# A change to a kernel

A Trainium2 kernel in raw Bass. Each change is traced through the code before it is run; then its result is given, and at the end why.

## The inputs

The reference program's inputs, by name, type and shape:

~~~text
dense_ctx: float32 [1024, 16]
ids: int32 [1024, 32]
tbl_0: float32 [1250, 64]
tbl_1: float32 [12500, 64]
tbl_2: float32 [12500, 64]
tbl_3: float32 [1250, 64]
tbl_4: float32 [125000, 64]
tbl_5: float32 [1250, 64]
tbl_6: float32 [1000, 64]
tbl_7: float32 [12500, 64]
tbl_8: float32 [12500, 64]
tbl_9: float32 [1250, 64]
tbl_10: float32 [12500, 64]
tbl_11: float32 [1250, 64]
tbl_12: float32 [125000, 64]
tbl_13: float32 [125000, 64]
tbl_14: float32 [1000, 64]
tbl_15: float32 [1000, 64]
tbl_16: float32 [12500, 64]
tbl_17: float32 [1000, 64]
tbl_18: float32 [12500, 64]
tbl_19: float32 [1000, 64]
tbl_20: float32 [12500, 64]
tbl_21: float32 [1000, 64]
tbl_22: float32 [1250, 64]
tbl_23: float32 [1000, 64]
tbl_24: float32 [1250, 64]
tbl_25: float32 [1250, 64]
tbl_26: float32 [1000, 64]
tbl_27: float32 [1000, 64]
tbl_28: float32 [1250, 64]
tbl_29: float32 [1000, 64]
tbl_30: float32 [1000, 64]
tbl_31: float32 [1000, 64]
W_top1: float32 [512, 512]
b_top1: float32 [512]
W_top2: float32 [512, 256]
b_top2: float32 [256]
W_top3: float32 [256, 1]
L0_rec_kernel: float32 [64, 496, 64]
~~~

## The kernel

This version passes the check below.

~~~python
import numpy as np
import concourse.bass as bass
from concourse import mybir
from contextlib import ExitStack
BATCH, FIELDS, EMBED, DENSE = 1024, 32, 64, 16
PAIRS = FIELDS * (FIELDS - 1) // 2
HID1, HID2 = 512, 256
P = 128
TILES = FIELDS // 2
SIZE = 256
BLOCKS = BATCH // SIZE
SUBS = SIZE // P
K_ORDER = []
for tile in range(TILES):
    K_ORDER += [((tile, s), (tile, s + 1)) for s in range(0, tile - 1, 2)]
    if tile % 4 == 3:
        K_ORDER.append(((tile - 2, tile - 3), (tile, tile - 1)))
    if tile % 8 == 7:
        K_ORDER.append((tile, None))
NK = len(K_ORDER)
WIDE = (6, 7, 8, 9, 10, 11, 12, 13)
IN_PASSES = [((tile, 0), (tile, 1)) for tile in range(2, TILES)] + [((tile, 2), (tile, 3)) for tile in WIDE]
DOUBLES = [double for double in K_ORDER if double not in IN_PASSES]
ND = len(DOUBLES)
QUADS = ND // 2
SLOTS = 16
ZGROUPS, ZROWS = 2, 4
PASSES = [(tile,) if tile in WIDE else (tile, tile + 1) for tile in range(2, TILES) if tile in WIDE or tile % 2 == 0]
NP = len(PASSES) * SUBS
SUMS = 16
SIDE_ROWS = 2 * (QUADS - SLOTS)
assert NK == 62 and ND == 40 and QUADS == 20 and NP == 22 and len(WIDE) == 8 and 2 * SIDE_ROWS + 16 == 32
def k_of(d):
    return K_ORDER.index(DOUBLES[d])
def self_tile(tile, bank, half, side):
    return tile - 7 + 4 * side + 2 * bank + half
def z_row(d, bank, half, side):
    q, first = divmod(d, 2)
    column_tile = 32 * (2 * first + bank)
    return (side, column_tile + 2 * q + half) if q < SLOTS else (2, column_tile + SIDE_ROWS * side + 2 * (q - SLOTS) + half)
def pass_row(tile, bank, field):
    return 16 * (tile // 2 - 1) + 8 * bank + 4 * (tile % 2) + field
def wide_row(tile, bank, field):
    column_tile, half = divmod(WIDE.index(tile), 2)
    return 32 * column_tile + 2 * SIDE_ROWS + 8 * half + 4 * bank + field - 4
NW = len(WIDE) * SUBS
def tile_of(d):
    return DOUBLES[d][0] if DOUBLES[d][1] is None else DOUBLES[d][1][0]
def pass_of(j):
    return PASSES[j // SUBS], j % SUBS
def by_scalar(j):
    return pass_of(j)[0][0] in WIDE
def wide_passes(k):
    return k // NP * NW + sum(by_scalar(j) for j in range(k % NP))
URING, PRING, CRING, RING, LANES = 3, 8, 3, 5, 8
BURST = 4
RATE = (5, 7)
def quads_behind(n):
    return range(max(0, n // 2 - 3), n // 2 - 1) if n % BURST == BURST - 1 else range(0)
LOOKED_UP = BLOCKS * TILES
SMALL, CHUNKS = 1000, 8
PART = SMALL // CHUNKS
SPLIT = ((0, 112), (112, PART))
FIELD_AT = list(range(FIELDS))
for here, there in ((4, 14), (5, 15), (7, 17), (8, 19), (9, 21)):
    FIELD_AT[here], FIELD_AT[there] = there, here
FRONT = (2, 3, 0, 1, 4)
BY_PRODUCT = tuple(m for m, tile in enumerate(FRONT) if tile >= 2)
PRODUCTS, FIRST_SMALL = len(BY_PRODUCT), 4
def tile_at(m):
    b, tile = divmod(m, TILES)
    return b, FRONT[tile] if b == 0 and tile < len(FRONT) else tile
IN_Z_PS = BY_PRODUCT[1:]
def copied_first(m):
    return max([n + 1 for n in range(m) if (n in IN_Z_PS) == (m in IN_Z_PS)], default=0) if m < len(FRONT) else m
def rows_needed(b, tile):
    return b * TILES + max(FRONT.index(t) if b == 0 and t in FRONT else t for t in range(tile + 1)) + 1
def lane_count(m):
    return 32 * SUBS * (m // LANES + (m % LANES not in BY_PRODUCT))
IN_TURN = [m for m in range(LOOKED_UP) if tile_at(m)[1] >= 4 and m not in BY_PRODUCT]
def tiles_in_front(m):
    place = IN_TURN.index(m) if m in IN_TURN else 0
    return max(0, m - LANES + 1, IN_TURN[place - RING] + 1 if place >= RING else 0)
AHEAD = 30
def pieces_in_front(m):
    return max(0, (4 * m - AHEAD) * (ND + NP) // (4 * TILES))
K_FIRST = [min(d for d, double in enumerate(K_ORDER) if (double[1] or double)[0] == tile) for tile in range(2, TILES)] + [NK]
K_AFTER_TILE = [max(0, tile - 3) for tile in range(2, TILES)]
START, GATHER, LANDING = 3.2, 1.25, 2.35
PIECE, QUAD, TURN, TRANSPOSE, COPY, FOLD, FILL, PRODUCT, COMPARE = 0.87, 0.87, 0.17, 0.33, 0.55, 0.5, 0.23, 3.5, 4.8
class Plan:
    def __init__(self):
        self.order, self.before, self.behind, self.quads, self.sums, self.folded = [], [], [], [], [], []
        self.fill = [0] * LOOKED_UP
        self.now, self.copied, self.issued, self.there, self.done, self.here = 5.6, 0, START, [], [], []
        self.open, self.passes, self.summed, self.folds, self.doubles, self.through, self.marks = [], 0, [], 0, 0, [0], [(0, 0, 0)]
        while self.doubles < BLOCKS * ND:
            self.step()
        while self.open:
            self.add_sums(SUMS, 0)
        if self.folds < BLOCKS:
            self.folded[-1] = self.folds
            self.folds += 1
    def landed(self, m):
        while len(self.there) <= m:
            n = len(self.there)
            if n in BY_PRODUCT:
                self.there.append(6.0 + COMPARE * (tile_at(n)[1] - 1) - PRODUCT)
                continue
            self.issued = max(self.issued, self.done[tiles_in_front(n) - 1] if tiles_in_front(n) else 0, self.through[pieces_in_front(n)]) + 2 * SUBS * GATHER
            self.there.append(self.issued - GATHER + LANDING)
        return self.there[m]
    def count(self):
        m = len(self.done)
        return 2 if m >= TILES and m % 2 == 0 else 1
    def next_there(self):
        return self.landed(len(self.done) + self.count() - 1)
    def left(self):
        n = self.doubles
        while n < BLOCKS * ND and rows_needed(n // ND, tile_of(n % ND)) <= len(self.done):
            n += 1
        return n - self.doubles
    def pass_there(self):
        b, j = divmod(self.passes, NP)
        return b < BLOCKS and len(self.open) < CRING and rows_needed(b, pass_of(j)[0][-1]) <= len(self.done)
    def transpose(self, into):
        m, count = len(self.done), self.count()
        if self.next_there() > self.now:
            if m < len(FRONT) and m not in BY_PRODUCT:
                self.fill[m] = int(0.8 * (self.next_there() - self.now) / FILL)
            self.now = self.next_there()
        into.append((m, count))
        if m in BY_PRODUCT:
            self.now = max(self.now + PRODUCT, 6.0 + COMPARE * (tile_at(m)[1] - 1))
        else:
            self.now += TURN + TRANSPOSE * count
        self.done += [self.now] * count
        self.copied = self.now + COPY
    def step(self):
        left, more = self.left(), len(self.done) < LOOKED_UP
        if more and (left == 0 or left == 1 and len(self.done) < TILES):
            if self.next_there() > self.now and self.pass_there():
                self.add_pass()
                return
            self.transpose(self.here)
            if left == 0:
                if self.left() and self.pass_there():
                    self.add_pass()
                if len(self.done) < TILES or not self.left():
                    return
        self.add_double()
    def append(self, what):
        self.order.append(what)
        self.before.append(self.here)
        self.here = []
        self.behind.append([])
        self.quads.append(range(0))
        self.sums.append([])
        self.folded.append(None)
        self.now += PIECE
        self.through.append(self.now + PIECE)
        self.mark()
        self.add_sums(RATE[len(self.open) == CRING or self.doubles >= (BLOCKS - 1) * ND], 2)
    def mark(self, quads=0):
        self.marks.append((self.now, len(self.order), quads or self.marks[-1][2]))
    def in_front(self, m, part):
        first, last = (next(mark[0] for mark in self.marks if mark[1] == n * (ND + NP)) for n in (1, BLOCKS))
        due = first + (last - first) / (4 * (LOOKED_UP - TILES)) * (4 * (m - TILES) - AHEAD + part)
        return max(mark for mark in self.marks if mark[0] <= max(0, due))
    def add_double(self):
        n = self.doubles
        b, d = divmod(n, ND)
        if self.left() and rows_needed(b, tile_of(d)) == len(self.done):
            self.now = max(self.now, self.copied)
        self.append((b, d, None))
        self.doubles += 1
        if n % BURST == BURST - 1:
            if self.pass_there():
                self.add_pass()
            if self.pass_there() and len(self.open) < 2:
                self.add_pass()
            if len(self.done) < LOOKED_UP and self.next_there() <= self.now - 1.5:
                self.transpose(self.behind[-1])
            self.quads[-1] = quads_behind(n)
            self.now += TURN
            for quad in self.quads[-1]:
                self.now += QUAD
                self.mark(quad + 1)
            self.now += TURN
            if self.summed and len(self.order) > self.summed[0] + 3:
                self.summed.pop(0)
                self.folded[-1] = self.folds
                self.folds += 1
                self.now += FOLD
    def add_pass(self):
        b, j = divmod(self.passes, NP)
        self.append((b, None, j))
        if by_scalar(j):
            self.open.append([len(self.order) - 1, b, j, 0])
        elif j == NP - 1:
            self.summed.append(len(self.order))
        self.passes += 1
    def add_sums(self, count, distance):
        while count > 0 and self.open and self.open[0][0] <= len(self.order) - 1 - distance:
            n, b, j, first = self.open[0]
            end = min(SUMS, first + count)
            count -= end - first
            self.sums[-1].append((b, j, first, end))
            self.open[0][3] = end
            if end == SUMS:
                self.open.pop(0)
PLAN = Plan()
AT = {what: n for n, what in enumerate(PLAN.order)}
PIECES = len(PLAN.order)
SELFS = [(b, d) for b, d, _ in PLAN.order if d is not None and DOUBLES[d][1] is None]
BACK_AT = AT[0, None, PASSES.index(WIDE[0:1]) * SUBS] - 3
assert PIECES == len(AT) == BLOCKS * (ND + NP) and PLAN.folds == BLOCKS
def tower(nc, ids, first_ids, tables, kern, dense, w1, b1, w2, b2, w3, out):
    f32, f32r, u32 = mybir.dt.float32, mybir.dt.float32r, mybir.dt.uint32
    ALU, ACT = mybir.AluOpType, mybir.ActivationFunctionType
    with ExitStack() as ctx:
        def sb(name, shape, dt=f32):
            return ctx.enter_context(nc.sbuf_tensor(name, shape, dt))
        def pb(name, shape):
            return ctx.enter_context(nc.psum_tensor(name, shape, f32))
        def sem(name):
            return ctx.enter_context(nc.semaphore(name))
        k_sb = sb("k_sb", [P, NK, 2, P])
        rows = sb("rows", [P, TILES, BATCH])
        nat = sb("nat", [P, RING, SUBS, P])
        nat03 = sb("nat03", [P, 2, SUBS, 4, P])
        prod = sb("prod", [P, PRING, 2, 2, SIZE])
        with nc.sbuf_tensor("id_row", [1, 2 * SIZE * PRODUCTS], f32r) as id_row, nc.sbuf_tensor("one_row", [1, PART], f32r) as one_row:
            pass
        pass_prod = sb("pass_prod", [P, CRING, 2, 2, SIZE])
        z_nat = sb("z_nat", [P, 2, SUBS, P])
        z_wide = sb("z_wide", [P, SUBS, P])
        zT = sb("zT", [P, ZROWS, BATCH])
        by_self = sb("by_self", [P, 2, 2, SIZE])
        w3_sb = sb("w3_sb", [P, HID2 // P])
        b1_sb = sb("b1_sb", [P, HID1 // P])
        b2_sb = sb("b2_sb", [P, HID2 // P])
        ids_sb = sb("ids_sb", [P, BATCH // P * FIELDS], u32)
        ident = sb("ident", [P, P])
        sel = sb("sel", [P, 62])
        w1_sb, w2_sb = rows[:, :, 0:P], rows[:, 0:HID1 * HID2 // P // P, P:2 * P]
        def cols_of(b):
            return slice(b * SIZE, (b + 1) * SIZE)
        k_flat = k_sb.rearrange("p d s n -> p (d s n)")
        small = [rows[0:PART, n, 2 * SIZE:] for n in range(4)]
        ones = [rows[0:PART, 4 + n, 2 * SIZE:] for n in range(12)] + [zT[0:PART, n, 2 * SIZE:] for n in range(4)]
        for t in range(2, PRODUCTS):
            spare = k_flat[0:PART, (NK - 20 * (t - 1)) * 2 * P:(NK - 20 * (t - 2)) * 2 * P].rearrange("p (x n) -> p x n", n=2 * SIZE)
            small += [spare[:, CHUNKS + h] for h in range(2)]
            ones += [spare[:, c] for c in range(CHUNKS)]
        small = [table.rearrange("p (c n) -> p c n", c=CHUNKS) for table in small]
        one_line = prod.rearrange("p r b s n -> p (r b s n)")[0:1]
        y_sb, row_number = prod[:, PRING - 1, 1, 1], nat03[:, 1, SUBS - 1, 3, 0:CHUNKS]
        small_ids = one_line[:, 0:2 * SIZE * PRODUCTS].bitcast(u32)
        id_numbers = prod.rearrange("p r b s n -> p (r b s n)")[0:PART, 20 * SIZE:20 * SIZE + 2 * SIZE * PRODUCTS].rearrange("p (t n) -> p t n", t=PRODUCTS)
        one_line = one_line[:, 8 * SIZE:8 * SIZE + PART]
        def h1T(g, cols):
            return k_flat[:, g * BATCH + cols.start:g * BATCH + cols.stop]
        def h2T(g, cols):
            return k_flat[:, (4 + g) * BATCH + cols.start:(4 + g) * BATCH + cols.stop]
        u_ps = pb("u_ps", [P, URING, 2, 2, SIZE])
        t_ps = pb("t_ps", [P, 2, SUBS, P])
        z_ps = pb("z_ps", [P, 2, SIZE])
        id_ps = [u_ps[0:PART, URING - 1, n].rearrange("p h n -> p (h n)") for n in range(2)]
        u_flat = u_ps.rearrange("p r h s n -> p (r h) (s n)")
        def h_ps(n):
            return u_flat[:, n % 6, :]
        ids_in, ident_zero, ident_ready = sem("ids_in"), sem("ident_zero"), sem("ident_ready")
        row_number_ready, ones_ready = sem("row_number_ready"), sem("ones_ready")
        small_ids_in, small_table_in = sem("small_ids_in"), [sem(f"small_table_in{t}") for t in range(PRODUCTS)]
        one_line_ready, one_row_ready, ids_copied, id_row_ready, ids_spread = sem("one_line_ready"), sem("one_row_ready"), sem("ids_copied"), sem("id_row_ready"), sem("ids_spread")
        sel_zero, sel_ready = sem("sel_zero"), sem("sel_ready")
        gathered = [sem(f"gathered{s}") for s in range(LANES)]
        transposed, rows_ready, by_self_in = sem("transposed"), sem("rows_ready"), sem("by_self_in")
        k_in = [sem(f"k_in{n}") for n in range(TILES)]
        u_ready, prod_ready, summed, z_out = sem("u_ready"), sem("prod_ready"), sem("summed"), sem("z_out")
        turned_back, nat_ready, wide_zero, pass_reduced = sem("turned_back"), sem("nat_ready"), sem("wide_zero"), sem("pass_reduced")
        z_zero, pass_summed, z_transposed, zT_out = sem("z_zero"), sem("pass_summed"), sem("z_transposed"), sem("zT_out")
        dense_in = [sem(f"dense_in{b}") for b in range(BLOCKS)]
        w1_in, w2_in, small_in = sem("w1_in"), sem("w2_in"), sem("small_in")
        h1_ps_ready, h1_ready, h2_ps_ready, h2_ready = sem("h1_ps_ready"), sem("h1_ready"), sem("h2_ps_ready"), sem("h2_ready")
        y_ps_ready, y_ready, stored = sem("y_ps_ready"), sem("y_ready"), sem("stored")
        def nat_of(m, s):
            b, tile = tile_at(m)
            return nat03[:, b % 2, s, tile, :] if tile < 4 else nat[:, IN_TURN.index(m) % RING, s, :]
        block_done = [max(AT[b, ND - 1, None], AT[b, None, NP - 1]) + 1 for b in range(BLOCKS)]
        block = ctx.enter_context(nc.Block())
        @block.gpsimd
        def _(pool):
            nc.gpsimd.memset(ident[:], 0.0).then_inc(ident_zero, 1)
            pool.wait_ge(ident_zero, 1)
            nc.gpsimd.affine_select(out=ident[:], in_=ident[:], compare_op=ALU.not_equal, fill=1.0, base=0,
                                    pattern=[[-1, P]], channel_multiplier=1).then_inc(ident_ready, 1)
            nc.gpsimd.iota(row_number[:], [[1, CHUNKS]], base=0, channel_multiplier=CHUNKS,
                           allow_small_or_imprecise_dtypes=True).then_inc(row_number_ready, 1)
            pool.wait_ge(ids_in, 16)
            for m in range(LOOKED_UP):
                if m in BY_PRODUCT:
                    continue
                b, tile = tile_at(m)
                if tiles_in_front(m):
                    pool.wait_ge(transposed, tiles_in_front(m))
                if tile == 0 and b >= 2:
                    pool.wait_ge(prod_ready, AT[b - 2, None, NP - 1] + 1)
                for n in range(SUBS):
                    for h in range(2):
                        _, pieces, quads = PLAN.in_front(m, 2 * n + h)
                        if pieces:
                            pool.wait_ge(u_ready, pieces)
                        if quads:
                            pool.wait_ge(summed, quads)
                        f = 2 * tile + h
                        col = (b * SUBS + n) * FIELDS + f
                        pool.indirect_dma_start(
                            nat_of(m, n)[:, h * EMBED:(h + 1) * EMBED], None, tables[f],
                            bass.IndirectOffsetOnAxis(ids_sb[:, col:col + 1], 0)).then_inc(gathered[m % LANES], 16)
            for m in range(LOOKED_UP - LANES, LOOKED_UP):
                pool.wait_ge(gathered[m % LANES], lane_count(m))
        @block.sync
        def _(sp):
            sp.dma_start(ids_sb[:], ids).then_inc(ids_in, 16)
            sp.dma_start(small_ids, first_ids).then_inc(small_ids_in, 16)
            def small_load(t):
                for h in range(2):
                    table = tables[FIRST_SMALL + 2 * t + h].rearrange("(p c) n -> p c n", c=CHUNKS)
                    for first, end in SPLIT:
                        sp.dma_start(small[2 * t + h][first:end], table[first:end]).then_inc(small_table_in[t], 16)
            for t in range(PRODUCTS):
                small_load(t)
            def by_self_load(n):
                b, d = SELFS[n]
                tile = DOUBLES[d][0]
                sp.wait_ge(rows_ready, b * TILES + tile + 1)
                if n > 0:
                    sp.wait_ge(prod_ready, AT[SELFS[n - 1] + (None,)] + 1)
                for bank in range(2):
                    for half in range(2):
                        t = self_tile(tile, bank, half, 0)
                        sp.dma_start(by_self[EMBED * half:EMBED * (half + 1), :, bank, :],
                                     rows[EMBED * (1 - bank):EMBED * (2 - bank), t:t + 5:4, cols_of(b)]).then_inc(by_self_in, 16)
            def dense_load(b):
                sp.dma_start(z_nat[:, b % 2, :, P - DENSE:P], dense[:, b * SUBS:(b + 1) * SUBS, :]).then_inc(dense_in[b], 16)
            for n, (first, end) in enumerate(zip(K_FIRST, K_FIRST[1:])):
                if K_AFTER_TILE[n] == 8:
                    by_self_load(0)
                if n == 0:
                    sp.wait_ge(gathered[FRONT.index(0)], lane_count(FRONT.index(0)))
                if K_AFTER_TILE[n]:
                    sp.wait_ge(transposed, K_AFTER_TILE[n])
                sp.dma_start(k_sb[:, first:end], kern[:, first:end]).then_inc(k_in[n + 2], 16)
            sp.dma_start(w3_sb[:], w3).then_inc(small_in, 16)
            sp.dma_start(b1_sb[:], b1).then_inc(small_in, 16)
            sp.dma_start(b2_sb[:], b2).then_inc(small_in, 16)
            sp.wait_ge(z_zero, 1)
            dense_load(0)
            dense_load(1)
            by_self_load(1)
            sp.wait_ge(prod_ready, block_done[0])
            sp.dma_start(w1_sb, w1).then_inc(w1_in, 16)
            sp.dma_start(w2_sb, w2).then_inc(w2_in, 16)
            for b in range(1, BLOCKS):
                by_self_load(2 * b)
                if b + 1 < BLOCKS:
                    sp.wait_ge(z_transposed, b)
                    dense_load(b + 1)
                by_self_load(2 * b + 1)
            sp.wait_ge(y_ready, 1)
            sp.dma_start(out.rearrange("o (k n) -> (o k) n", k=4), y_sb[0:P:32, :]).then_inc(stored, 16)
            sp.wait_ge(stored, 16)
        @block.scalar
        def _(act):
            def rows_out(m, count):
                b, tile = tile_at(m)
                act.wait_ge(transposed, m + count)
                if m in IN_Z_PS:
                    nc.scalar.activation(rows[:, tile, cols_of(b)], z_ps[:, 0], ACT.Copy).then_inc(rows_ready, 1)
                else:
                    nc.scalar.activation(rows[:, tile:tile + count, cols_of(b)],
                                         t_ps[:, 0:count].rearrange("p t n c -> p t (n c)"), ACT.Copy).then_inc(rows_ready, count)
            def add_along(b, j, first, end):
                tiles, s = pass_of(j)
                if first == 0:
                    act.wait_ge(prod_ready, AT[b, None, j] + 1)
                    if b > 0 and tiles == WIDE[0:1] and s == 0:
                        act.wait_ge(summed, b * QUADS)
                for x in range(first, end):
                    bank, t, field = x // 8, x // 4 % 2, x % 4
                    of = pass_prod[:, (b * NP + j) % CRING, bank, t, field * EMBED:(field + 1) * EMBED]
                    if t == 1:
                        row = wide_row(tiles[0], bank, 4 + field)
                        to = z_wide[:, s, row:row + 1]
                    else:
                        row = pass_row(tiles[0], bank, field)
                        to = z_nat[:, b % 2, s, row:row + 1]
                    op = nc.scalar.activation(of, of, ACT.Copy, accum_out=to)
                if end == SUMS:
                    op.then_inc(pass_summed, 1)
            def z_evacuate(b, g):
                act.wait_ge(summed, b * QUADS + min(QUADS, (g + 1) * SLOTS))
                if g == 0:
                    nc.scalar.activation(zT[:, 0:2, cols_of(b)], z_ps[:], ACT.Copy).then_inc(z_out, 1)
                else:
                    nc.scalar.activation(zT[:, 2, cols_of(b)], z_ps[:, 0, :], ACT.Copy).then_inc(z_out, 1)
            def zT_evacuate(b):
                act.wait_ge(z_transposed, b + 1)
                nc.scalar.activation(zT[:, ZROWS - 1, cols_of(b)], t_ps[:, 0].rearrange("p n c -> p (n c)"), ACT.Copy).then_inc(zT_out, 1)
            act.wait_ge(ident_ready, 1)
            nc.scalar.activation(y_sb[:, 0:1], ident[:, 0:1], ACT.Copy)
            for t in range(PRODUCTS):
                act.wait_ge(ids_spread, t + 1)
                nc.scalar.activation(id_numbers[:, t], id_ps[t % 2], ACT.Copy).then_inc(ids_copied, 1)
            for n, (b, d, j) in enumerate(PLAN.order):
                for m, count in PLAN.before[n]:
                    if m == len(FRONT):
                        act.wait_ge(z_zero, 1)
                        act.wait_ge(wide_zero, 1)
                    rows_out(m, count)
                for which in PLAN.sums[n]:
                    add_along(*which)
                for m, count in PLAN.behind[n]:
                    rows_out(m, count)
                if n == BACK_AT:
                    act.wait_ge(turned_back, 1)
                    nc.scalar.activation(nat03[:, 0, :, 2:4, :].rearrange("p s t c -> p t s c"), t_ps[:], ACT.Copy).then_inc(nat_ready, 1)
                for q in PLAN.quads[n]:
                    if q % QUADS in (SLOTS - 1, QUADS - 1):
                        z_evacuate(q // QUADS, q % QUADS // SLOTS)
                if PLAN.folded[n] is not None:
                    zT_evacuate(PLAN.folded[n])
            z_evacuate(BLOCKS - 1, ZGROUPS - 1)
            act.wait_ge(small_in, 48)
            def h1_out(n):
                m, cols = n % 4, slice(n // 4 * 512, (n // 4 + 1) * 512)
                act.wait_ge(h1_ps_ready, n + 1)
                nc.scalar.activation(h1T(m, cols), h_ps(n), ACT.Relu, bias=b1_sb[:, m:m + 1]).then_inc(h1_ready, 1)
            for n in range(8):
                h1_out(n)
            for n in range(4):
                m, cols = n % 2, slice(n // 2 * 512, (n // 2 + 1) * 512)
                act.wait_ge(h2_ps_ready, n + 1)
                nc.scalar.activation(h2T(m, cols), h_ps(8 + n), ACT.Relu, bias=b2_sb[:, m:m + 1]).then_inc(h2_ready, 1)
            act.wait_ge(y_ps_ready, 1)
            nc.scalar.activation(y_sb[0:97, :], h_ps(12)[0:97, 0:(BATCH // 4)], ACT.Copy).then_inc(y_ready, 1)
        @block.vector
        def _(dve):
            nc.vector.memset(one_line, 1.0).then_inc(one_line_ready, 1)
            nc.vector.memset(sel[:], 0.0).then_inc(sel_zero, 1)
            nc.vector.memset(z_nat[:], 0.0).then_inc(z_zero, 1)
            nc.vector.memset(z_wide[:], 0.0).then_inc(wide_zero, 1)
            dve.wait_ge(one_line_ready, 1)
            nc.vector.tensor_copy(one_row[:], one_line).then_inc(one_row_ready, 1)
            dve.wait_ge(sel_zero, 1)
            nc.vector.memset(sel[0:EMBED, 30:31], 1.0).then_inc(sel_ready, 1)
            nc.vector.memset(sel[EMBED:P, 31:32], 1.0).then_inc(sel_ready, 1)
            dve.wait_ge(small_ids_in, 16)
            for t in range(PRODUCTS):
                part = slice(2 * SIZE * t, 2 * SIZE * (t + 1))
                nc.vector.tensor_copy(id_row[:, part], small_ids[:, part]).then_inc(id_row_ready, 1)
            dve.wait_ge(row_number_ready, 1)
            for n in range(PRODUCTS * CHUNKS):
                t, c = divmod(n, CHUNKS)
                dve.wait_ge(ids_copied, t + 1)
                for h in range(2):
                    half = slice(SIZE * h, SIZE * (h + 1))
                    nc.vector.tensor_scalar(ones[n][:, half], id_numbers[:, t, half], row_number[0:PART, c:c + 1], None, ALU.is_equal).then_inc(ones_ready, 1)
            def multiply_double(n, b, d):
                u, a = u_ps[:, n % URING], b * ND + d
                to = prod[:, a % PRING]
                dve.wait_ge(u_ready, n + 1)
                if a >= PRING:
                    dve.wait_ge(summed, (a - PRING) // 2 + 1)
                one, two = DOUBLES[d]
                if two is not None:
                    by = rows[:, one[1]:two[1] + 1:two[1] - one[1], cols_of(b)]
                    nc.vector.tensor_tensor(to, u, by.unsqueeze(1).to_broadcast([P, 2, 2, SIZE]), ALU.mult).then_inc(prod_ready, 1)
                else:
                    dve.wait_ge(by_self_in, 64 * (SELFS.index((b, d)) + 1))
                    nc.vector.tensor_tensor(to, u, by_self.rearrange("p s b n -> p b s n"), ALU.mult).then_inc(prod_ready, 1)
            def multiply_pass(n, b, j):
                u, k = u_ps[:, n % URING], b * NP + j
                dve.wait_ge(u_ready, n + 1)
                if k >= CRING and by_scalar((k - CRING) % NP):
                    dve.wait_ge(pass_summed, wide_passes(k - CRING + 1))
                tiles, s = pass_of(j)
                if tiles[0] in WIDE:
                    if b == 0:
                        dve.wait_ge(nat_ready, 1)
                    by = nat03[:, b % 2, s].rearrange("p (x t) n -> p x (t n)", x=2).unsqueeze(1)
                else:
                    by = nat03[:, b % 2, s, 0:2].rearrange("p t n -> p (t n)").unsqueeze(1).unsqueeze(1)
                nc.vector.tensor_tensor(pass_prod[:, k % CRING], u, by.to_broadcast([P, 2, 2, SIZE]), ALU.mult).then_inc(prod_ready, 1)
                if not by_scalar(j):
                    row = pass_row(tiles[0], 0, 0)
                    if b >= 2:
                        dve.wait_ge(z_transposed, b - 1)
                    dve.wait_ge(prod_ready, n + 1)
                    nc.vector.tensor_reduce(z_nat[:, b % 2, s, row:row + SUMS], pass_prod[:, k % CRING].rearrange("p h t (f n) -> p (h t f) n", f=4),
                                            mybir.AxisListType.X, ALU.add).then_inc(pass_reduced, 1)
            for n, (b, d, j) in enumerate(PLAN.order):
                if d is not None:
                    multiply_double(n, b, d)
                else:
                    multiply_pass(n, b, j)
        @block.tensor
        def _(pe):
            def fill(n, count):
                if count and n >= URING:
                    pe.wait_ge(prod_ready, n - URING + 1)
                for _ in range(count):
                    nc.tensor.matmul(u_ps[:, n % URING, 0, 0, 0:P], ident[:], ident[:], start=True, stop=True)
            def transpose(m, count, folds, turned):
                for t in range(m, m + count):
                    pe.wait_ge(gathered[t % LANES], lane_count(t))
                pe.wait_ge(rows_ready, copied_first(m))
                if folds:
                    pe.wait_ge(zT_out, folds)
                if turned:
                    pe.wait_ge(nat_ready, 1)
                for t in range(count):
                    for s in range(SUBS):
                        op = nc.tensor.transpose(t_ps[:, t, s, :], nat_of(m + t, s), ident[:])
                op.then_inc(transposed, count)
            def turn_back(tiles):
                pe.wait_ge(rows_ready, tiles)
                for t in range(2):
                    for s in range(SUBS):
                        op = nc.tensor.transpose(t_ps[:, t, s, :], rows[:, 2 + t, s * P:(s + 1) * P], ident[:])
                op.then_inc(turned_back, 1)
            def spread_ids(t):
                pe.wait_ge(id_row_ready, t + 1)
                if t >= 2:
                    pe.wait_ge(ids_copied, t - 1)
                nc.tensor.matmul(id_ps[t % 2], one_row[:], id_row[:, 2 * SIZE * t:2 * SIZE * (t + 1)], start=True, stop=True).then_inc(ids_spread, 1)
            def look_up(m):
                t = tile_at(m)[1] - 2
                place = z_ps[:, 0] if m in IN_Z_PS else t_ps[:, 0].rearrange("p s n -> p (s n)")
                pe.wait_ge(small_table_in[t], 16 * len(SPLIT) * 2)
                if copied_first(m):
                    pe.wait_ge(rows_ready, copied_first(m))
                for c in range(CHUNKS):
                    for h in range(2):
                        pe.wait_ge(ones_ready, 2 * (t * CHUNKS + c) + h + 1)
                        op = nc.tensor.matmul(place[EMBED * h:EMBED * (h + 1)], small[2 * t + h][:, c],
                                              ones[t * CHUNKS + c][:, SIZE * h:SIZE * (h + 1)], start=c == 0, stop=c == CHUNKS - 1)
                op.then_inc(transposed, 1)
            def fold(b, tiles):
                pe.wait_ge(pass_summed, (b + 1) * NW)
                pe.wait_ge(pass_reduced, (b + 1) * (NP - NW))
                pe.wait_ge(dense_in[b], 16)
                pe.wait_ge(rows_ready, tiles)
                if b > 0:
                    pe.wait_ge(zT_out, b)
                for s in range(SUBS):
                    op = nc.tensor.transpose(t_ps[:, 0, s, :], z_nat[:, b % 2, s, :], ident[:])
                op.then_inc(z_transposed, 1)
            def interact(n, b, d):
                if n >= URING:
                    pe.wait_ge(prod_ready, n - URING + 1)
                pe.wait_ge(rows_ready, rows_needed(b, tile_of(d)))
                for side in range(2):
                    u = u_ps[:, n % URING, :, side, :]
                    if DOUBLES[d][1] is not None:
                        tile = DOUBLES[d][side][0]
                        for h in range(2):
                            part = slice(EMBED * h, EMBED * (h + 1))
                            op = nc.tensor.matmul(u[:, h, :], k_sb[part, k_of(d), side, :], rows[part, tile, cols_of(b)], start=True, stop=True)
                    else:
                        for turn in range(2):
                            for h in range(2):
                                half = turn ^ h
                                tile = self_tile(DOUBLES[d][0], h, half, side)
                                part, into = slice(EMBED * h, EMBED * (h + 1)), slice(EMBED * half, EMBED * (half + 1))
                                op = nc.tensor.matmul(u[into, h, :], k_sb[part, k_of(d), side, into],
                                                      rows[part, tile, cols_of(b)], start=True, stop=True)
                op.then_inc(u_ready, 1)
            def interact_pass(n, b, j):
                tiles, s = pass_of(j)
                at = b * SIZE + s * P
                if n >= URING:
                    pe.wait_ge(prod_ready, n - URING + 1)
                pe.wait_ge(rows_ready, rows_needed(b, tiles[-1]))
                for t, tile in enumerate(tiles):
                    k = K_ORDER.index(((tile, 0), (tile, 1)))
                    for h in range(2):
                        part = slice(EMBED * h, EMBED * (h + 1))
                        if tile in WIDE:
                            op = nc.tensor.matmul(u_ps[:, n % URING, h].rearrange("p x n -> p (x n)"), rows[part, tile, at:at + P],
                                                  k_sb[part, k:k + 2].rearrange("p d s n -> p (d s n)"), start=True, stop=True)
                        else:
                            op = nc.tensor.matmul(u_ps[:, n % URING, h, t, :], rows[part, tile, at:at + P],
                                                  k_sb[part, k].rearrange("p s n -> p (s n)"), start=True, stop=True)
                op.then_inc(u_ready, 1)
            def add_up(quad):
                b, q = divmod(quad, QUADS)
                g, slot = divmod(q, SLOTS)
                if slot == 0 and (b, g) != (0, 0):
                    pe.wait_ge(z_out, b * ZGROUPS + g)
                pe.wait_ge(prod_ready, AT[b, 2 * q + 1, None] + 1)
                a, last = 2 * quad, slot == SLOTS - 1 or q == QUADS - 1
                if g == 0:
                    for k in range(4):
                        op = nc.tensor.matmul(z_ps[32 * k:32 * k + 32, :, :], sel[:, 30 - 2 * slot:62 - 2 * slot],
                                              prod[:, (a + k // 2) % PRING, k % 2], start=slot == 0, stop=last)
                else:
                    for side in range(2):
                        row = SIDE_ROWS * side + 2 * slot
                        for k in range(4):
                            op = nc.tensor.matmul(z_ps[32 * k:32 * k + 32, 0, :], sel[:, 30 - row:62 - row],
                                                  prod[:, (a + k // 2) % PRING, k % 2, side], start=slot == side == 0, stop=False)
                    if last:
                        pe.wait_ge(pass_summed, (b + 1) * NW)
                        for s in range(SUBS):
                            for k in range(4):
                                op = nc.tensor.matmul(z_ps[32 * k:32 * k + 32, 0, s * P:(s + 1) * P], z_wide[:, s, 32 * k:32 * k + 32], ident[:],
                                                      start=False, stop=s == SUBS - 1)
                op.then_inc(summed, 1)
            pe.wait_ge(ident_ready, 1)
            pe.wait_ge(one_row_ready, 1)
            fill(0, 4)
            for t in range(PRODUCTS):
                spread_ids(t)
            pe.wait_ge(sel_ready, 2)
            k_here, tiles, folds = 1, 0, 0
            for n, (b, d, j) in enumerate(PLAN.order):
                for m, count in PLAN.before[n]:
                    fill(n, PLAN.fill[m])
                    if m in BY_PRODUCT:
                        look_up(m)
                    else:
                        transpose(m, count, folds, n > BACK_AT)
                    tiles += count
                needed = tile_of(d) if d is not None else pass_of(j)[0][-1]
                while k_here < needed:
                    k_here += 1
                    pe.wait_ge(k_in[k_here], 16)
                if d is not None:
                    interact(n, b, d)
                else:
                    interact_pass(n, b, j)
                for m, count in PLAN.behind[n]:
                    transpose(m, count, folds, n > BACK_AT)
                    tiles += count
                if n == BACK_AT:
                    turn_back(tiles)
                for quad in PLAN.quads[n]:
                    add_up(quad)
                if PLAN.folded[n] is not None:
                    fold(PLAN.folded[n], tiles)
                    folds += 1
            for quad in range(BLOCKS * QUADS - BURST // 2, BLOCKS * QUADS):
                add_up(quad)
            def h1_product(n):
                m, cols = n % 4, slice(n // 4 * 512, (n // 4 + 1) * 512)
                for r in range(ZROWS):
                    op = nc.tensor.matmul(h_ps(n), w1_sb[:, r * (HID1 // P) + m, :], zT[:, r, cols], start=r == 0, stop=r == ZROWS - 1)
                op.then_inc(h1_ps_ready, 1)
            pe.wait_ge(w1_in, 16)
            pe.wait_ge(z_out, (BLOCKS - 2) * ZGROUPS)
            pe.wait_ge(zT_out, BLOCKS - 2)
            pe.wait_ge(prod_ready, PIECES)
            for n in range(4):
                h1_product(n)
            pe.wait_ge(z_out, BLOCKS * ZGROUPS)
            pe.wait_ge(zT_out, BLOCKS)
            for n in range(4, 8):
                if n >= 6:
                    pe.wait_ge(h1_ready, n - 5)
                h1_product(n)
            pe.wait_ge(w2_in, 16)
            for n in range(4):
                m, cols = n % 2, slice(n // 2 * 512, (n // 2 + 1) * 512)
                pe.wait_ge(h1_ready, max(4 * (n // 2 + 1), n + 3))
                for g in range(HID1 // P):
                    op = nc.tensor.matmul(h_ps(8 + n), w2_sb[:, g * (HID2 // P) + m, :], h1T(g, cols), start=g == 0, stop=g == HID1 // P - 1)
                op.then_inc(h2_ps_ready, 1)
            pe.wait_ge(small_in, 48)
            for g in range(HID2 // P):
                for k in range(4):
                    if k % 2 == 0:
                        pe.wait_ge(h2_ready, k + g + 1)
                    op = nc.tensor.matmul(h_ps(12)[32 * k:32 * k + 1, 0:(BATCH // 4)], w3_sb[:, g:g + 1], h2T(g, slice(k * (BATCH // 4), (k + 1) * (BATCH // 4))),
                                          start=g == 0, stop=g == HID2 // P - 1)
            op.then_inc(y_ps_ready, 1)
def kernel(**inputs):
    import concourse.bacc as bacc
    from concourse.bass_utils import run_bass_kernel_spmd
    nc = bacc.Bacc("TRN2", target_bir_lowering=False, num_devices=1)
    arrays = {}
    def dram(name, a):
        a = np.ascontiguousarray(a)
        arrays[name] = a
        return nc.dram_tensor(name, a.shape, mybir.dt.from_np(a.dtype), kind="ExternalInput").ap()
    k_in = np.asarray(inputs["L0_rec_kernel"])
    w1_in = np.asarray(inputs["W_top1"])
    first = [r * (2 * FIELDS - r - 1) // 2 - r - 1 for r in range(FIELDS)]
    k_rows = np.zeros((2, EMBED, NK, 2, 2, EMBED), k_in.dtype)
    w1_rows = np.zeros((ZROWS, P, HID1), w1_in.dtype)
    for k, double in enumerate(K_ORDER):
        for side in range(2):
            for bank in range(2):
                for half in range(2):
                    if double[1] is not None:
                        tile, s = double[side]
                        moves, other = FIELD_AT[2 * tile + bank], FIELD_AT[2 * s + half]
                    else:
                        t = self_tile(double[0], bank, half, side)
                        moves, other = FIELD_AT[2 * t + bank], FIELD_AT[2 * t + 1 - bank]
                    pair = first[min(moves, other)] + max(moves, other)
                    k_rows[bank, :, k, side, half] = k_in[:, pair] if moves > other else k_in[:, pair].T
                    if double in DOUBLES:
                        w1_rows[z_row(DOUBLES.index(double), bank, half, side)] = w1_in[pair]
                    elif s >= 2:
                        w1_rows[2, wide_row(tile, bank, 2 * s + half)] = w1_in[pair]
                    else:
                        w1_rows[ZROWS - 1, pass_row(tile, bank, 2 * s + half)] = w1_in[pair]
    w1_rows[ZROWS - 1, P - DENSE:P] = w1_in[PAIRS:]
    ids = np.asarray(inputs["ids"])[:, FIELD_AT]
    first_ids = ids[0:SIZE, FIRST_SMALL:FIRST_SMALL + 2 * PRODUCTS].T.reshape(1, -1).view(np.uint32)
    ids = ids.reshape(BATCH // P, P, FIELDS).transpose(1, 0, 2).reshape(P, -1).view(np.uint32)
    args = [dram("ids", ids), dram("first_ids", first_ids), [dram(f"tbl_{f}", np.asarray(inputs[f"tbl_{f}"])) for f in FIELD_AT],
            dram("kern", k_rows.reshape(P, NK, 2, P)), dram("dense", np.asarray(inputs["dense_ctx"]).reshape(BATCH // P, P, DENSE).transpose(1, 0, 2)),
            dram("w1", w1_rows.transpose(1, 0, 2).reshape(P, -1, P)), dram("b1", np.asarray(inputs["b_top1"]).reshape(-1, P).T),
            dram("w2", np.asarray(inputs["W_top2"]).reshape(-1, P, HID2).transpose(1, 0, 2).reshape(P, -1, P)),
            dram("b2", np.asarray(inputs["b_top2"]).reshape(-1, P).T),
            dram("w3", np.asarray(inputs["W_top3"]).reshape(-1, P).T)]
    out = nc.dram_tensor("out", (1, BATCH), mybir.dt.float32, kind="ExternalOutput").ap()
    tower(nc, *args, out)
    r = run_bass_kernel_spmd(nc, [arrays], core_ids=[0])
    return r.results[0]["out"].reshape(BATCH, 1)
~~~

## The check

Each version is built for the chip and then run in the instruction-level simulator with its race detector on. The run must end, and the outputs must be finite and agree with the reference within bounds. A version can fail by a data race, a semaphore race, a deadlock, NaN or inf, wrong values, a read of memory that it has not written, or a refusal by the build. The simulator fills memory that was never written with NaN and refuses most reads of bytes that still belong to an earlier tile.

## Change 1, to the kernel above

~~~diff
--- before.py
+++ after.py
@@ -18,7 +18,7 @@
     if tile % 8 == 7:
         K_ORDER.append((tile, None))
 NK = len(K_ORDER)
-WIDE = (6, 7, 8, 9, 10, 11, 12, 13)
+WIDE, REDUCED = (8, 9, 10, 11), (2, 14)
 IN_PASSES = [((tile, 0), (tile, 1)) for tile in range(2, TILES)] + [((tile, 2), (tile, 3)) for tile in WIDE]
 DOUBLES = [double for double in K_ORDER if double not in IN_PASSES]
 ND = len(DOUBLES)
@@ -29,7 +29,7 @@
 NP = len(PASSES) * SUBS
 SUMS = 16
 SIDE_ROWS = 2 * (QUADS - SLOTS)
-assert NK == 62 and ND == 40 and QUADS == 20 and NP == 22 and len(WIDE) == 8 and 2 * SIDE_ROWS + 16 == 32
+assert NK == 62 and ND == 44 and QUADS == 22 and NP == 18 and len(WIDE) == 4 and 2 * SIDE_ROWS + 8 == 32
 def k_of(d):
     return K_ORDER.index(DOUBLES[d])
 def self_tile(tile, bank, half, side):
@@ -41,17 +41,17 @@
 def pass_row(tile, bank, field):
     return 16 * (tile // 2 - 1) + 8 * bank + 4 * (tile % 2) + field
 def wide_row(tile, bank, field):
-    column_tile, half = divmod(WIDE.index(tile), 2)
-    return 32 * column_tile + 2 * SIDE_ROWS + 8 * half + 4 * bank + field - 4
-NW = len(WIDE) * SUBS
+    return 32 * WIDE.index(tile) + 2 * SIDE_ROWS + 4 * bank + field - 4
+WIDE_DONE = SUBS * (PASSES.index(WIDE[-1:]) + 1 - 1)
+NS = NP - len(REDUCED) * SUBS
 def tile_of(d):
     return DOUBLES[d][0] if DOUBLES[d][1] is None else DOUBLES[d][1][0]
 def pass_of(j):
     return PASSES[j // SUBS], j % SUBS
 def by_scalar(j):
-    return pass_of(j)[0][0] in WIDE
-def wide_passes(k):
-    return k // NP * NW + sum(by_scalar(j) for j in range(k % NP))
+    return pass_of(j)[0][0] not in REDUCED
+def scalar_passes(k):
+    return k // NP * NS + sum(by_scalar(j) for j in range(k % NP))
 URING, PRING, CRING, RING, LANES = 3, 8, 3, 5, 8
 BURST = 4
 RATE = (5, 7)
@@ -60,6 +60,8 @@
 LOOKED_UP = BLOCKS * TILES
 SMALL, CHUNKS = 1000, 8
 PART = SMALL // CHUNKS
+BY_VECTOR = 6
+BY_SCALAR = CHUNKS - BY_VECTOR
 SPLIT = ((0, 112), (112, PART))
 FIELD_AT = list(range(FIELDS))
 for here, there in ((4, 14), (5, 15), (7, 17), (8, 19), (9, 21)):
@@ -85,9 +87,9 @@
 def pieces_in_front(m):
     return max(0, (4 * m - AHEAD) * (ND + NP) // (4 * TILES))
 K_FIRST = [min(d for d, double in enumerate(K_ORDER) if (double[1] or double)[0] == tile) for tile in range(2, TILES)] + [NK]
-K_AFTER_TILE = [max(0, tile - 3) for tile in range(2, TILES)]
+K_AFTER_TILE = [{8: 4, 9: 4, 10: 8}.get(tile, max(0, tile - 3)) for tile in range(2, TILES)]
 START, GATHER, LANDING = 3.2, 1.25, 2.35
-PIECE, QUAD, TURN, TRANSPOSE, COPY, FOLD, FILL, PRODUCT, COMPARE = 0.87, 0.87, 0.17, 0.33, 0.55, 0.5, 0.23, 3.5, 4.8
+PIECE, QUAD, TURN, TRANSPOSE, COPY, FOLD, FILL, PRODUCT, COMPARE = 0.87, 0.87, 0.17, 0.33, 0.55, 0.5, 0.23, 3.5, 3.8
 class Plan:
     def __init__(self):
         self.order, self.before, self.behind, self.quads, self.sums, self.folded = [], [], [], [], [], []
@@ -213,7 +215,7 @@
 AT = {what: n for n, what in enumerate(PLAN.order)}
 PIECES = len(PLAN.order)
 SELFS = [(b, d) for b, d, _ in PLAN.order if d is not None and DOUBLES[d][1] is None]
-BACK_AT = AT[0, None, PASSES.index(WIDE[0:1]) * SUBS] - 3
+BACK_AT = next(n for n in range(PIECES) if PLAN.quads[n])
 assert PIECES == len(AT) == BLOCKS * (ND + NP) and PLAN.folds == BLOCKS
 def tower(nc, ids, first_ids, tables, kern, dense, w1, b1, w2, b2, w3, out):
     f32, f32r, u32 = mybir.dt.float32, mybir.dt.float32r, mybir.dt.uint32
@@ -272,6 +274,7 @@
             return u_flat[:, n % 6, :]
         ids_in, ident_zero, ident_ready = sem("ids_in"), sem("ident_zero"), sem("ident_ready")
         row_number_ready, ones_ready = sem("row_number_ready"), sem("ones_ready")
+        distance_ready, ones_by_act = sem("distance_ready"), sem("ones_by_act")
         small_ids_in, small_table_in = sem("small_ids_in"), [sem(f"small_table_in{t}") for t in range(PRODUCTS)]
         one_line_ready, one_row_ready, ids_copied, id_row_ready, ids_spread = sem("one_line_ready"), sem("one_row_ready"), sem("ids_copied"), sem("id_row_ready"), sem("ids_spread")
         sel_zero, sel_ready = sem("sel_zero"), sem("sel_ready")
@@ -346,7 +349,7 @@
             def dense_load(b):
                 sp.dma_start(z_nat[:, b % 2, :, P - DENSE:P], dense[:, b * SUBS:(b + 1) * SUBS, :]).then_inc(dense_in[b], 16)
             for n, (first, end) in enumerate(zip(K_FIRST, K_FIRST[1:])):
-                if K_AFTER_TILE[n] == 8:
+                if n == 10 - 2:
                     by_self_load(0)
                 if n == 0:
                     sp.wait_ge(gathered[FRONT.index(0)], lane_count(FRONT.index(0)))
@@ -391,11 +394,11 @@
                 for x in range(first, end):
                     bank, t, field = x // 8, x // 4 % 2, x % 4
                     of = pass_prod[:, (b * NP + j) % CRING, bank, t, field * EMBED:(field + 1) * EMBED]
-                    if t == 1:
+                    if tiles[0] in WIDE and t == 1:
                         row = wide_row(tiles[0], bank, 4 + field)
                         to = z_wide[:, s, row:row + 1]
                     else:
-                        row = pass_row(tiles[0], bank, field)
+                        row = pass_row(tiles[0] if tiles[0] in WIDE else tiles[t], bank, field)
                         to = z_nat[:, b % 2, s, row:row + 1]
                     op = nc.scalar.activation(of, of, ACT.Copy, accum_out=to)
                 if end == SUMS:
@@ -414,12 +417,24 @@
             for t in range(PRODUCTS):
                 act.wait_ge(ids_spread, t + 1)
                 nc.scalar.activation(id_numbers[:, t], id_ps[t % 2], ACT.Copy).then_inc(ids_copied, 1)
+            def make_ones(t):
+                for c in range(BY_VECTOR, CHUNKS):
+                    nc.scalar.activation(ones[t * CHUNKS + c], id_numbers[:, t], ACT.Abs, scale=-1.0, bias=row_number[0:PART, c:c + 1]).then_inc(distance_ready, 1)
+                for c in range(BY_VECTOR, CHUNKS):
+                    act.wait_ge(distance_ready, t * BY_SCALAR + c - BY_VECTOR + 1)
+                    nc.scalar.activation(ones[t * CHUNKS + c], ones[t * CHUNKS + c], ACT.Relu, scale=-1.0, bias=1.0).then_inc(ones_by_act, 1)
+            act.wait_ge(row_number_ready, 1)
+            act.wait_ge(ids_copied, PRODUCTS)
+            for t in range(2):
+                make_ones(t)
             for n, (b, d, j) in enumerate(PLAN.order):
                 for m, count in PLAN.before[n]:
                     if m == len(FRONT):
                         act.wait_ge(z_zero, 1)
                         act.wait_ge(wide_zero, 1)
                     rows_out(m, count)
+                    if m in BY_PRODUCT[:-2]:
+                        make_ones(BY_PRODUCT.index(m) + 2)
                 for which in PLAN.sums[n]:
                     add_along(*which)
                 for m, count in PLAN.behind[n]:
@@ -464,6 +479,8 @@
             dve.wait_ge(row_number_ready, 1)
             for n in range(PRODUCTS * CHUNKS):
                 t, c = divmod(n, CHUNKS)
+                if c >= BY_VECTOR:
+                    continue
                 dve.wait_ge(ids_copied, t + 1)
                 for h in range(2):
                     half = slice(SIZE * h, SIZE * (h + 1))
@@ -485,7 +502,7 @@
                 u, k = u_ps[:, n % URING], b * NP + j
                 dve.wait_ge(u_ready, n + 1)
                 if k >= CRING and by_scalar((k - CRING) % NP):
-                    dve.wait_ge(pass_summed, wide_passes(k - CRING + 1))
+                    dve.wait_ge(pass_summed, scalar_passes(k - CRING + 1))
                 tiles, s = pass_of(j)
                 if tiles[0] in WIDE:
                     if b == 0:
@@ -544,13 +561,16 @@
                     pe.wait_ge(rows_ready, copied_first(m))
                 for c in range(CHUNKS):
                     for h in range(2):
-                        pe.wait_ge(ones_ready, 2 * (t * CHUNKS + c) + h + 1)
+                        if c < BY_VECTOR:
+                            pe.wait_ge(ones_ready, 2 * (t * BY_VECTOR + c) + h + 1)
+                        else:
+                            pe.wait_ge(ones_by_act, t * BY_SCALAR + c - BY_VECTOR + 1)
                         op = nc.tensor.matmul(place[EMBED * h:EMBED * (h + 1)], small[2 * t + h][:, c],
                                               ones[t * CHUNKS + c][:, SIZE * h:SIZE * (h + 1)], start=c == 0, stop=c == CHUNKS - 1)
                 op.then_inc(transposed, 1)
             def fold(b, tiles):
-                pe.wait_ge(pass_summed, (b + 1) * NW)
-                pe.wait_ge(pass_reduced, (b + 1) * (NP - NW))
+                pe.wait_ge(pass_summed, (b + 1) * NS)
+                pe.wait_ge(pass_reduced, (b + 1) * (NP - NS))
                 pe.wait_ge(dense_in[b], 16)
                 pe.wait_ge(rows_ready, tiles)
                 if b > 0:
@@ -613,7 +633,7 @@
                             op = nc.tensor.matmul(z_ps[32 * k:32 * k + 32, 0, :], sel[:, 30 - row:62 - row],
                                                   prod[:, (a + k // 2) % PRING, k % 2, side], start=slot == side == 0, stop=False)
                     if last:
-                        pe.wait_ge(pass_summed, (b + 1) * NW)
+                        pe.wait_ge(pass_summed, b * NS + WIDE_DONE)
                         for s in range(SUBS):
                             for k in range(4):
                                 op = nc.tensor.matmul(z_ps[32 * k:32 * k + 32, 0, s * P:(s + 1) * P], z_wide[:, s, 32 * k:32 * k + 32], ident[:],
~~~

### Trace

1. Hunks in order.
   - `WIDE` shrinks to 8..11 and `REDUCED` = (2, 14) appears. The assert expects ND 44, QUADS 22, NP 18.
   - `wide_row`, `WIDE_DONE`, `NS`, `by_scalar` and `scalar_passes` set rows of `z_wide`/`z_nat` and counts of `pass_summed`/`pass_reduced`.
   - `BY_VECTOR` = 6 and `BY_SCALAR` = 2 split the one-hot chunks.
   - `K_AFTER_TILE` and `COMPARE` change load gates and plan times.
   - `BACK_AT` becomes the first piece that has quads.
   - Two semaphores are added: `distance_ready` and `ones_by_act`.
   - `by_self_load(0)` is tied to n == 8.
   - `add_along` picks other rows.
   - ACT gains `make_ones`, and DVE skips chunks 6 and 7.
   - `multiply_pass`, `look_up`, `fold` and `add_up` get new waits.

2. Constants. PASSES is (2,3),(4,5),(6,7),(8),(9),(10),(11),(12,13),(14,15): nine entries, so NP = 18. IN_PASSES has 14 + 4 = 18, so ND = 62 - 18 = 44 and QUADS = 22. SIDE_ROWS = 2*(22-16) = 12, and 24 + 8 = 32. The assert holds.

3. Do rows collide in `z_ps` group 1? `z_row` reaches 12 + 10 + 1 = 23 inside a column tile. `wide_row` gives 24 + 4*bank + (0..3), which is 24..31, one column tile per wide tile. The selector `sel[:, 30 - row:62 - row]` has row at most 22, giving 8:40, inside 62 columns. Host weights use the same functions. The rows are disjoint.

4. `add_along` for pass (4,5). PE writes `u_ps[:, n % URING, h, t, :]` with four fields of 64, so x = 8*bank + 4*t + field matches. The row is `pass_row(tiles[t], bank, field)`: for tile 5, bank 1, field 3 this is 16+8+4+3 = 31. Tile 4, bank 0, field 0 gives 16. For a wide tile, t == 1 still goes to `z_wide`. The largest row is tile 15 at 111, below the dense columns at 112.

5. Scalar counts. The scalar passes are indices 1..7, so NS = 14. `WIDE_DONE` = 2*(6+1-1) = 12; scalar passes through tile 11 are indices 1..6, twelve increments, and ACT issues them in plan order. `fold` waits for 14 and for `pass_reduced` 4 per block. DVE reduces j = 0,1,16,17, four increments. The counts agree.

6. Is `z_nat` zeroed before ACT's earlier writes? ACT waits for `z_zero` only when m == 5 comes up in `PLAN.before`. Pass (4,5) needs six rows, so it follows m = 5. Could m = 5 sit in `behind`, where no such wait stands? `behind` fills only after double n = 3, and d3 is the tile 6 double (d0 tile 3, d1 tile 4, d2 tile 5). So m = 5 is in `before`, and the wait stands ahead of the writes.

7. Reuse of `z_nat[:, b % 2]` at b >= 2. The newly scalar passes j = 2.. do not wait for `z_transposed` themselves. They wait for `prod_ready` of their piece, and DVE reaches that piece only after j = 0 and 1, both reduced, where `dve.wait_ge(z_transposed, b - 1)` stands. Closed through DVE's order.

8. `pass_prod` ring of 3. Consecutive scalar passes are held back by `len(self.open) < CRING`. Around 16, 17, 18 a previous user may still be open in the plan: 17 reuses 14's slot. DVE at index n would then wait for sums planned at n or later. PE can proceed through the interaction of n + 2 because its wait is n - URING + 1, and ACT can take sums at n..n + 3. That is at least 20 additions at rate 5, more than the 16 left for pass 14. The fold comes at index n + 4 or later. In the burst pattern the second pass needs open < 2, so at most pass 15 remains, and 25 additions cover it. No cycle is found, though the plan's floating-point times are not fully worked out here.

9. `z_wide` across blocks. Except in the last block, the last quad of a block is issued behind double 44(b+1)+3. The bursts give about three scalar passes per two bursts, so 12 of them fit in about eight of eleven bursts, leaving room before PE's wait. The reverse wait, `act.wait_ge(summed, b * QUADS)`, now belongs to pass j = 6 rather than j = 4, later in the block, so it has more room.

10. `BACK_AT`. `quads_behind(3)` is range(0,0), and `quads_behind(7)` is range(0,2). d7 is ((5,4),(7,6)), with tiles through 7 done. If passes are appended after it, they can only be from (2,3),(4,5),(6,7), so the first wide pass still follows and DVE's `nat_ready` wait can be met. PE's `turn_back(tiles)` waits for all copies out of `t_ps`. ACT runs `behind` copies before its `turned_back` wait, in PE's order. Later transposes wait for `nat_ready` through n > BACK_AT. The first `add_up` into `z_ps` follows the same `rows_ready` wait, which covers m = 4's copy. No bank overlap.

11. Kernel loads. Tiles 8 and 9 load after 4 transposes and cover k 15..22. Tile 10 covers 23..27. The third lookup's spare memory starts at k = 42, first covered by tile 13 (40..45), still gated at 10, past `look_up(4)`. `by_self_load(0)` needs `rows_ready` 8, which needs kernels only up to tile 7, already issued. No cycle.

12. `make_ones`. PRODUCTS = 3. Abs(-id + row) is an exact integer; Relu(1 - x) gives 1 at equality and 0 elsewhere. Both functions are cheap filler in every table set, per the Trainium skill's ScalarE page. Bias is a [125,1] fp32 column over 125 partitions, and operands are in SBUF. For t = 0 chunks 6,7 are rows tiles 10,11 in columns 512 up; t = 1 uses zT rows 2,3; t = 2 the spare. The in-place Relu waits for `distance_ready` t*2 + 1, then + 2, so the same-engine read is ordered.

13. Sources. `row_number` is guarded by `row_number_ready`, and id numbers by `ids_copied` 3. Who overwrites them? id numbers occupy `prod` elements 5120..6655, slots 5 and 6, first rewritten by double 5 at tile 7. `row_number` lies in `nat03` block 1 tile 3, gathered at m = 19 after `transposed` 12. Both follow `look_up(4)`, which waits for `ones_by_act` 6.

14. Does lookup deadlock? ACT makes t = 0 and 1 before the plan loop. `BY_PRODUCT[:-2]` is (0,), so t = 2 follows the copy of m = 0, needing only `look_up(0)` and counts 1,2. `look_up(4)` needs 5,6. DVE posts 12 increments per t, matching 2*(t*6+c)+h+1. Every wait has its producer earlier.

15. Weighing. No certain fault is found. The riskiest new access is ACT's writes to `z_nat` for narrow passes, closed by the m == len(FRONT) wait in block 0 and by DVE's `z_transposed` wait later. The residual risk is a planning cycle around `pass_prod` reuse or the fold. The forecast is that the version passes.

Verdict before the run: it passes the check (chance of passing: 83 in 100).

### Result

The version passed the check. It also gave the right result on a Trainium2 chip.

## Why change 1 passed

A near version deadlocked:

~~~text
DeadlockException: Deadlock detected!
simulate(): machine quiescent with 38 timeline(s) still parked — deadlock:
  core 0 I-112: parked on SemWait { wait: SyncWait { sync_type: semaphore, id: 145, ant_name: Some("u_ready"), wait_mode: sem_ge_imm, wait_value: Some(1), wait_reg: None }, receive_overhead_ns: 8 }
  core 0 I-1315: parked on SemWait { wait: SyncWait { sync_type: semaphore, id: 126, ant_name: Some("transposed"), wait_mode: sem_ge_imm, wait_value: Some(1), wait_reg: None }, receive_overhead_ns: 0 }
[cut]
~~~

From that version to this one:

~~~diff
--- before.py
+++ after.py
@@ -418,4 +418,14 @@
                 act.wait_ge(ids_spread, t + 1)
                 nc.scalar.activation(id_numbers[:, t], id_ps[t % 2], ACT.Copy).then_inc(ids_copied, 1)
+            def make_ones(t):
+                for c in range(BY_VECTOR, CHUNKS):
+                    nc.scalar.activation(ones[t * CHUNKS + c], id_numbers[:, t], ACT.Abs, scale=-1.0, bias=row_number[0:PART, c:c + 1]).then_inc(distance_ready, 1)
+                for c in range(BY_VECTOR, CHUNKS):
+                    act.wait_ge(distance_ready, t * BY_SCALAR + c - BY_VECTOR + 1)
+                    nc.scalar.activation(ones[t * CHUNKS + c], ones[t * CHUNKS + c], ACT.Relu, scale=-1.0, bias=1.0).then_inc(ones_by_act, 1)
+            act.wait_ge(row_number_ready, 1)
+            act.wait_ge(ids_copied, PRODUCTS)
+            for t in range(2):
+                make_ones(t)
             for n, (b, d, j) in enumerate(PLAN.order):
                 for m, count in PLAN.before[n]:
@@ -424,4 +434,6 @@
                         act.wait_ge(wide_zero, 1)
                     rows_out(m, count)
+                    if m in BY_PRODUCT[:-2]:
+                        make_ones(BY_PRODUCT.index(m) + 2)
                 for which in PLAN.sums[n]:
                     add_along(*which)
~~~

The riskiest point is the hand-over of one-hot chunks 6 and 7. DVE now skips them with `if c >= BY_VECTOR: continue`, and `look_up` waits for them on a new semaphore, `ones_by_act`. Its only incrementing line is the Relu in `make_ones`. `for t in range(2): make_ones(t)` posts counts 1 to 4 before ACT enters the plan loop, which covers `look_up(0)` and `look_up(1)`. `make_ones(2)`, run after the copy of m = 0, posts 5 and 6 for `look_up(4)`. It needs only `look_up(0)` to have finished, so the order has no cycle.

The near version lacks both the function and its calls. PE would stop in `look_up(0)` at c = 6, on `pe.wait_ge(ones_by_act, 1)`, with the count at 0. The increment of `transposed` comes after that loop, and the first `interact` comes later still. The message shows waits for `transposed` 1 and `u_ready` 1. The printed lines do not name the engines. `u_ready` 1 is awaited by DVE's first piece, and may be awaited by Pool's gate in front of a gather (`pool.wait_ge(u_ready, pieces)`). `transposed` 1 is awaited by ACT's `rows_out(0, 1)`, by SP's gate for the tile 4 kernels and by Pool before m = 8. The printed part does not name `ones_by_act`.

The deciding rule comes from the code: a wait needs an increment that can be reached without passing that wait. Inside `make_ones`, the wait on `distance_ready` orders the in-place Relu after the Abs.

The trace in hindsight. The forecast was right. Step 14 decided it: it matched counts 1, 2 and 5, 6 to the ACT calls and placed `make_ones(2)` after the copy of m = 0. Step 12 closed the in-place Relu, and step 13 the id numbers and `row_number`. The recounted values agree: 44 doubles, 22 quads, 14 scalar passes and 4 reduced ones per block, `WIDE_DONE` 12, slots 5 and 6.

Steps 8 and 9 rest on estimates of the plan ("at least 20 additions", "about eight of eleven bursts"), not on a worked-out order. The pass shows that the built plan does not deadlock there. Step 15 ranks the `z_nat` writes as the riskiest access, but the near run points to the missing increments of `ones_by_act`, which step 14 had closed.

To carry over. When part of a producer's loop moves to another engine under a new semaphore, match each awaited count to an increment, and check that the new producer reaches it without needing the result of the work that waits.
